# A change to a kernel

A Trainium2 kernel in raw Bass. Each change is traced through the code before it is run; then its result is given, and at the end why.

## The inputs

The reference program's inputs, by name, type and shape:

~~~text
x: float32 [3125, 128]
src: int32 [53125]
dst: int32 [53125]
edge_attr_32: float32 [53125, 32]
L0_gnn_W: float32 [128, 128]
L0_gnn_att: float32 [256]
L0_gnn_bias: float32 [128]
L1_gnn_Wq: float32 [128, 128]
L1_gnn_bq: float32 [128]
L1_gnn_Wk: float32 [128, 128]
L1_gnn_bk: float32 [128]
L1_gnn_Wv: float32 [128, 128]
L1_gnn_bv: float32 [128]
L1_gnn_We: float32 [32, 8]
L1_gnn_be: float32 [8]
L1_gnn_Wo: float32 [128, 128]
L1_gnn_bo: float32 [128]
L1_gnn_gamma: float32 [128]
L1_gnn_beta: float32 [128]
~~~

## The kernel

This version passes the check below. Parts that the changes do not touch are left out, as marked.

~~~python
from contextlib import ExitStack
import concourse.bass as bass
from concourse import mybir
F32 = mybir.dt.float32
BF16 = mybir.dt.bfloat16
I32 = mybir.dt.int32
ALU = mybir.AluOpType
ACT = mybir.ActivationFunctionType
AX = mybir.AxisListType
NODES, EDGES, F, ED, H = 3125, 53125, 128, 32, 8
DH = F // H
P = 128
BN = 125
BLOCKS = NODES // BN
TILES = -(-EDGES // P)
FULL = EDGES // P
REST = EDGES - FULL * P
GV = P // H
GROUPS = -(-(TILES + BLOCKS - 1) // GV)
VISITS = GROUPS * GV
UNROLL = 3
QV = 4
VP = 112
VK = VISITS // VP
GK = VP // GV
SLOT = DH + 2
W0 = F + H
W1 = 2 * F
ROW = 2 * P + 2
ATTR_C = 16
PAD_DST = 4000
BIG = float(2 ** 100)
# ... lines 33 to 39 stand in the diff
def gnn_kernel(nc, x, src, dst, edge_attr, w0, att, bias0, wq, bq, wk, bk, wv, bv, we, be, wo, bo, gamma,
               beta, out):
    ctx = ExitStack()
    def sb(name, shape, dt=F32):
        return ctx.enter_context(nc.sbuf_tensor(name, shape, dt))
    def sem(name):
        return ctx.enter_context(nc.semaphore(name))
    def wait(eng, s, value):
        if not isinstance(value, int) or value > 0:
            if isinstance(s, Signal):
                eng.wait_ge(s.s, s.base + value)
            else:
                eng.wait_ge(s, value)
    with ctx:
        edge_rows = nc.dram_tensor("edge_rows", (TILES + 1, ROW), I32, kind="Internal").ap()
        bias_rows = nc.dram_tensor("bias_rows", (TILES + 1, P * H), F32, kind="Internal").ap()
        attr_tail = nc.dram_tensor("attr_tail", (GROUPS * ATTR_C, ED), F32, kind="Internal").ap()
        table0 = nc.dram_tensor("table0", (NODES, W0), F32, kind="Internal").ap()
        table1 = nc.dram_tensor("table1", (NODES, W1), F32, kind="Internal").ap()
        xs = sb("xs", [BN, BLOCKS, F])
        hn = sb("hn", [BN, BLOCKS, F])
        h0b = sb("h0b", [P, VISITS * H])
        h0 = h0b[0:BN, 0:BLOCKS * W0].rearrange("p (b f) -> p b f", f=W0)
        ebias = h0b[:, 0:VISITS * H].rearrange("p (v h) -> p v h", h=H)
        nd = sb("nd", [BN, BLOCKS, 2 * H])
# ... lines 65 to 67 left out
        eb_nat = qe[:, 0:VISITS * H]
        q_sb = qe[0:BN, 0:BLOCKS * F].rearrange("p (b f) -> p b f", f=F)
        G = sb("G", [P, UNROLL, GV, W1])
        kv = G[0:BN, :, :, :].rearrange("p u v f -> p (u v f)")[:, 0:BLOCKS * W1].rearrange(
            "p (b f) -> p b f", f=W1)
        work = G[0:BN, :, :, :].rearrange("p u v f -> p (u v f)")[:, 0:BLOCKS * F].rearrange(
            "p (b f) -> p b f", f=F)
        work2 = G[0:BN, :, :, :].rearrange("p u v f -> p (u v f)")[:, BLOCKS * F:2 * BLOCKS * F].rearrange(
# ... lines 76 to 80 left out
        S = sb("S", [P, UNROLL, GV, BN])
        ST_ = sb("ST", [P, GV, P])
        ST = ST_[0:BN, :, :]
# ... lines 84 to 87 left out
        rows = sb("rows", [P, 2, VISITS])
        chain_pen = rows[0:H, :, :]
        offs = [rows[32 * k + 32:32 * k + 33, 0, :].bitcast(I32) for k in range(3)]
        def views(tensor, start, shapes):
            made, at = [], start
            for parts, shape, dt in shapes:
# ... lines 94 to 99 left out
                names = "abc"[:len(shape)]
                made.append(v.rearrange(f"p ({' '.join(names)}) -> p {' '.join(names)}", **dict(zip(names, shape)))
                            if len(shape) > 1 else v)
# ... lines 103 to 108 stand in the diff
        HT, Rep = views(ST_[:, :, :].rearrange("p v e -> p (v e)"), 0, (
            (P, (2, 3 * BN), F32), (VP, (GK, GV * H), F32)))
        nst_, rows_f = views(PV[:, :, :, :].rearrange("p v h k -> p (v h k)"), 0, (
            (BN, (6, BLOCKS * H), F32), (VP, (VK, ROW), F32)))
        nst = nst_.rearrange("p k (b h) -> p k b h", h=H)
        pen = sb("pen", [P, GROUPS, P + 1], BF16)
        pcur = sb("pcur", [P, UNROLL, P + 1], BF16)
        idx_all = sb("idx_all", [P, VISITS + UNROLL * GV], I32)
        idx_stage = sb("idx_stage", [P, UNROLL, GV], I32)
        lid = sb("lid", [P, VISITS])
        first_lid = sb("first_lid", [H, GROUPS])
# ... lines 120 to 126 left out
        D = sb("D", [H, UNROLL, 2, GV + 1])
# ... lines 128 to 161 left out
        Wqkv = sb("Wqkv", [P, 3 * F])
        Wo = sb("Wo", [P, F])
        WeBD = sb("WeBD", [P, QV, H])
        rowv = sb("rowv", [BN, 7, F])
        be_r = sb("be_r", [P, H])
        st = sb("st", [BN, 6, BLOCKS])
        bank = [ctx.enter_context(nc.psum_tensor(f"bank{i}", [P, 512], F32)) for i in range(8)]
        tp = bank[0:2]
        ex = bank[2:4]
        ms = bank[4:6]
        sT = bank[6]
        sm = bank[7]
        s_dst, s_x, s_w, s_pad, s_er, s_bz = (sem(n) for n in (
# ... lines 175 to 186 left out
        s_idx0 = sem("first_indices")
        s_watt, s_wps, s_wc = sem("att_blocks"), sem("weights_products"), sem("weights_ready")
        s_tab = [sem("table0_out"), sem("table1_out")]
# ... lines 190 to 197 stand in the diff
                         ps_ready=1, pT=1, pcols=1, pv_ready=4, mm_done=GV, acc_added=GV, df=2, r8_ready=1,
                         ohf_ready=1, al_mm=1, al_ready=1, rescaled=1, idx_staged=1, pcur_ready=1)
        loop_sem = {k: sem(k) for k in LOOP_SEMS}
        class Layer:
            def __init__(self, n):
                self.sem = {k: sem(f"{k}_{n}") for k in NODE_SEMS} | loop_sem
                self.base = {k: (n == 1) * GROUPS * v for k, v in LOOP_SEMS.items()}
            def __getitem__(self, k):
                return Signal(self.sem[k], self.base.get(k, 0))
        L = [Layer(0), Layer(1)]
        s_gath = [[sem(f"gathered_{u}_{j}") for j in range(GV // QV)] for u in range(UNROLL)]
        a_T, a_Te, a_mm, a_out = sem("attrT_ps"), sem("attrT"), sem("bias_mm"), sem("bias_sb")
        s_fin_on, s_fT, s_fTe, s_fo, s_fh = (sem(n) for n in ("mean_msgs", "msgsT_ps", "msgsT", "projected", "projected_used"))
        X1 = sem("x1_ready")
        NODE_SEMS = NODE_SEMS[:5]
        F_ = Layer("f")
        NPOOL = 16
# ... lines 215 to 220 stand in the diff
            with eng.Fori(1, (GROUPS - 1) // UNROLL) as i:
                for k in range(UNROLL):
                    step(UNROLL * i + (1 + k), (1 + k) % UNROLL, i + (1 + k) // UNROLL, True, True, True)
            for g in range(GROUPS, GROUPS + behind):
                step(g, g % UNROLL, g // UNROLL, False, g == GROUPS, True)
        @block.sync
        def _(sp):
# ... lines 228 to 245 left out
            sp.dma_start(xs[:, :, :], x.rearrange("(b p) f -> p b f", p=BN)).then_inc(s_x, 16)
            m = EDGES - 127 * TILES
            sp.dma_start(attr_tail[0:m, :], edge_attr[127 * TILES:EDGES, :]).then_inc(s_tail, 16)
# ... lines 249 to 252 left out
            sp.dma_start(bias_rows[TILES:TILES + 1, :], acc[0:1, :, :].rearrange("p b f -> p (b f)")[:, 0:P * H]).then_inc(s_bz, 16)
            table0_v = table0.rearrange("(b p) f -> p b f", p=BN)
            for n, (b0, nb) in enumerate(CHUNKS):
                wait(sp, L[0]["feat_out"], n + 1)
                sp.dma_start(table0_v[:, b0:b0 + nb, :], h0[:, b0:b0 + nb, :]).then_inc(s_tab[0], 16)
            sp.wait_ge(s_tail, 48)
            sp.wait_ge(s_penfree, -(-GROUPS // 3))
            def step(g, u, i, new, mid, old):
                wait(sp, a_T, g - UNROLL + 1)
                to = attr_in[:, u, :]
                for lo, hi in ((0, 112), (112, 127)):
                    sp.dma_start(to[lo:hi, :],
                                 bass.AP(tensor=edge_attr.tensor, offset=lo * TILES * ED + g * (ATTR_C * ED),
                                         ap=[[TILES * ED, hi - lo], [1, ATTR_C * ED]])).then_inc(s_attr[u], 16)
# ... lines 267 to 283 stand in the diff
            sp.wait_ge(s_er, 160)
            sp.wait_ge(s_bz, 16)
        @block.gpsimd
        def _(pool):
            n = [0]
            Rep4 = Rep.rearrange("p r (v h) -> p r v h", h=H)
            def then(ins):
                n[0] += 1
                ins.then_inc(s_pool, 1)
                pool.wait_ge(s_pool, n[0])
# ... lines 294 to 330 left out
            def gathers(n, table, w):
                s = L[n]
# ... lines 333 to 340 left out
                                bass.IndirectOffsetOnAxis(ap=idx_stage[:, u, v:v + 1], axis=0)
                            ).then_inc(s_gath[u][j], 16)
                run_groups(pool, step, behind=0)
# ... lines 344 to 359 stand in the diff
            for k in range(2):
                act.dma_start(attc[:, k:k + 1], att.rearrange("(t p a) -> t p a", p=P, a=1)[k]).then_inc(s_w, 16)
            for k, w in enumerate((wq, wk, wv)):
                act.dma_start(Wqkv[:, F * k:F * k + F], w).then_inc(s_w, 16)
            act.dma_start(Wo[:, :], wo).then_inc(s_w, 16)
            act.wait_ge(s_v, 5)
            for c in range(QV):
                act.dma_start(WeBD[ED * c:ED * c + ED, c, :], we).then_inc(s_w, 16)
            for k, b in enumerate((bias0, bq, bk, bv, bo, gamma, beta)):
                act.dma_start(rowv[:, k, :], b.rearrange("(a f) -> a f", a=1).to_broadcast([BN, F])).then_inc(s_w, 16)
            act.dma_start(be_r[:, :], be.rearrange("(a f) -> a f", a=1).to_broadcast([P, H])).then_inc(s_w, 16)
            act.wait_ge(s_vt, 2)
            act.activation(idx_all[:, 0:VISITS], tp[0][:, 0:VISITS], ACT.Copy).then_inc(s_vte, 1)
            act.activation(lid[:, :], tp[1][:, 0:VISITS], ACT.Copy).then_inc(s_vte, 1)
            act.wait_ge(s_vte, 2)
            act.activation(idx_stage[:, :, :].rearrange("p u v -> p (u v)"), idx_all[:, 0:UNROLL * GV], ACT.Copy).then_inc(s_idx0, 1)
            act.wait_ge(s_vt, 3)
            for k, w in enumerate((H * SLOT, F, 3 * 2 * H)):
                act.activation(offs[k], ex[0][0:1, 0:VISITS], ACT.Copy, scale=float(w)).then_inc(s_vte, 1)
            act.wait_ge(s_vt, 4)
            for k in range(2):
                to = chain_pen[:, k, :].rearrange("p (g v) -> p g v", v=GV)
                act.activation(to[:, :, ::-1] if k else to, bank[4 + k][0:H, 0:VISITS].rearrange("p (g v) -> p g v", v=GV),
# ... lines 383 to 412 stand in the diff
                wait(act, s_penfree, c - 1)
                act.activation(prod[:, c % 2, 0:ng * (P + 2)], ms[c % 2][:, 0:ng * (P + 2)], ACT.Copy,
                               scale=BIG).then_inc(s_pene, 1)
            def layer(n):
                s = L[n]
                pen_f = pen[:, :, :].rearrange("p g e -> p (g e)")
                def evac(g, j):
                    wait(act, s["t_done"], 4 * g + j + 1)
                    wait(act, s["expanded"], 4 * (g - 1) + j + 1)
                    act.activation((ST if n else ST_b)[:, QV * j:QV * j + QV, :],
                                   tp[j % 2][0:BN, :].rearrange("p (v e) -> p v e", v=QV), ACT.Copy).then_inc(s.sem["st_ready"], 1)
                def step(g, u, i, new, mid, old):
                    q = g - 1
                    k = 2 - n
                    if mid and n == 0:
                        wait(act, s["scoreT"], q + 1)
                        wait(act, s["dd_ready"], 2 * q)
                        act.activation(esT[:, :], sT[:, P:2 * P], ACT.Copy).then_inc(s.sem["esT_ready"], 1)
# ... lines 431 to 437 left out
                    if new:
                        if n == 0:
# ... lines 440 to 445 left out
                            act.activation(attrT[:, :], ex[1][:, :], ACT.Copy).then_inc(a_Te, 1)
# ... lines 447 to 450 left out
                    if new:
# ... lines 452 to 454 left out
                        act.activation(pcur[:, u, :], pen_f[:, bass.ds(g * (P + 1), P + 1)], ACT.Copy).then_inc(s.sem["pcur_ready"], 1)
                        for j in range(GV // QV):
                            act.wait_ge(s_gath[u][j], gathered(n, u, i))
                        act.activation(idx_stage[:, u, :], idx_all[:, bass.ds((g + UNROLL) * GV, GV)], ACT.Copy).then_inc(s.sem["idx_staged"], 1)
                    if mid:
                        wait(act, s["pT"], q + 1)
                        wait(act, s["mm_done"], GV * q)
                        act.activation(PV[:, :, :, DH:DH + k].rearrange("p v h k -> p (v h) k"),
                                       sT[:, 2 * P:(2 + k) * P].rearrange("p (k c) -> p c k", k=k), ACT.Copy).then_inc(s.sem["pcols"], 1)
                    if new and n == 0:
                        wait(act, a_mm, g + 1)
                        act.activation(eb_nat[:, bass.ds(g * (ATTR_C * H), ATTR_C * H)], sm[:, 256:256 + ATTR_C * H],
                                       ACT.Copy).then_inc(a_out, 1)
                run_groups(act, step)
            act.wait_ge(s_penfree, -(-GROUPS // 3))
# ... lines 470 to 487 stand in the diff
            t4 = TILES // QV
            pe.wait_ge(s_const, 2)
            pe.wait_ge(s_fl, 1)
            for w in range(2):
                for k in range(QV):
                    last = pe.matmul(bank[w][0:BLOCKS - 1, k:TILES:QV], FLB_[:, w * QV + k, :], ident[0:t4, 0:t4], start=True, stop=True)
            last.then_inc(s_flT, 1)
            pe.wait_ge(s_ge, 1)
            pe.matmul(bank[2][0:VP, 0:TILES], ones[0:BLOCKS - 1, 0:VP], ge[:, 1, :], start=True, stop=True).then_inc(s_diff, 1)
# ... lines 497 to 501 left out
            for k in range(VK):
                last = pe.transpose(tp[0][:, VP * k:VP * k + VP], rows_f[:, k, 0:P], iv)
            last.then_inc(s_vt, 1)
            pe.wait_ge(s_vlid, 1)
            for k in range(VK):
                last = pe.transpose(tp[1][:, VP * k:VP * k + VP], lid_v[:, k, :], iv)
            last.then_inc(s_vt, 1)
            for k in range(VK):
                last = pe.matmul(ex[0][0:1, VP * k:VP * k + VP], vstat[:, 5, k:k + 1], iv, start=True, stop=True)
            last.then_inc(s_vt, 1)
            for m in range(2):
                for k in range(VK):
                    last = pe.matmul(bank[4 + m][0:H, VP * k:VP * k + VP],
                                     chain_b[:, m, k, :], iv, start=True, stop=True)
            last.then_inc(s_vt, 1)
# ... lines 517 to 528 stand in the diff
                wait(pe, L[0]["feat_out"], n - 1)
                wait(pe, L[0]["feat_done"], n - 1)
                for k in range(nb):
                    last = pe.matmul(ex[n % 2][0:BN, k * (F + 2 * H):(k + 1) * (F + 2 * H)], HT[:, n % 2, k * BN:k * BN + BN],
                                     WA[:, :], start=True, stop=True)
                last.then_inc(L[0].sem["feat"], 1)
            pe.wait_ge(s_const, 3)
            pe.wait_ge(s_vte, 7)
            for c in range(-(-GROUPS // 3)):
                wait(pe, s_pene, c - 1)
                for g in range(3 * c, min(3 * c + 3, GROUPS)):
                    last = pe.matmul(ms[c % 2][:, (g % 3) * (P + 2):(g % 3 + 1) * (P + 2)],
                                     Rep[:, g % GK, :], rows_f[:, g // GK, P:ROW],
                                     start=True, stop=True)
                last.then_inc(s_pent, 1)
            def layer(n):
# ... lines 545 to 547 left out
                def one_hot_T(g, u, j):
                    wait(pe, s["S_ready"], 4 * g + j + 1)
                    wait(pe, s["st_ready"], 4 * g + j - 1)
                    for k in range(QV):
                        last = pe.transpose(tp[j % 2][0:BN, k * P:k * P + P], S[:, u, QV * j + k, :], ident[:, :])
                    last.then_inc(s.sem["t_done"], 1)
                def expand(g, j):
# ... lines 555 to 559 left out
                    for k in range(QV):
                        v = QV * j + k
                        off = pe.snap(regs[v], min_val=0, max_val=(BLOCKS - 1) * width)
                        if n:
                            last = pe.matmul(ex[j % 2][:, k * F:k * F + F], ST[:, v, :], nodes[:, bass.ds(off, F)], start=True, stop=True)
                            continue
                        for part in range(3):
                            last = pe.matmul(ex[0][:, v * 2 * H:(v + 1) * 2 * H], ST_b[:, v, :],
# ... lines 568 to 580 left out
                def step(g, u, i, new, mid, old):
# ... lines 582 to 609 left out
                    if mid:
# ... lines 611 to 615 left out
                        for k in range(2):
                            last = pe.matmul(sm[:, 64 + GV * k:64 + GV * k + GV], HselT[:, :, :].rearrange("p v h -> p (v h)"),
# ... lines 618 to 639 left out
                    if new and n == 0:
                        pe.wait_ge(s_attr[u], 48 * (i + 1))
                        wait(pe, a_Te, g)
                        for k in range(QV):
                            last = pe.transpose(ex[1][:, k * P:k * P + P], attr_in[:, u, k * P:k * P + P], ident[:, :])
                        last.then_inc(a_T, 1)
# ... lines 646 to 656 left out
                    if new and n == 0:
                        wait(pe, a_Te, g + 1)
                        wait(pe, a_out, g)
                        wait(pe, s["al_ready"], g)
                        for k in range(QV):
                            last = pe.matmul(sm[:, 256 + 32 * k:256 + 32 * k + 32], attrT[:, k * P:k * P + P],
                                             WeBD[:, :, :].rearrange("p c h -> p (c h)"), start=True, stop=True)
                        last.then_inc(a_mm, 1)
                run_groups(pe, step)
            pe.wait_ge(s_w, 19 * 16)
            wait(pe, L[0]["feat_done"], len(CHUNKS) + 1)
            layer(0)
            m = 0
            for n, (b0, nb) in enumerate(CHUNKS):
# ... lines 671 to 678 stand in the diff
            for h in range(H):
                wait(pe, s_ebe, h - 1)
                for k in range(VK):
                    pe.transpose(ms[h % 2][:, VP * k:VP * k + VP], bias_v[:, k, :, h], ident[0:VP, 0:VP]).then_inc(s_ebt, 1)
# ... lines 683 to 689 stand in the diff
                last.then_inc(s_fT, 1)
                pe.wait_ge(s_fTe, n + 1)
                wait(pe, s_fh, n - 1)
                for k in range(nb):
                    last = pe.matmul(ex[n % 2][0:BN, k * F:k * F + F], HT[:, n % 2, k * BN:k * BN + BN], Wo[:, :],
                                     start=True, stop=True)
                last.then_inc(s_fo, 1)
        @block.vector
        def _(ve):
            n_v = [0]
            def then(ins):
                n_v[0] += 1
                ins.then_inc(s_v, 1)
                ve.wait_ge(s_v, n_v[0])
            regs = [ve.alloc_register(f"ve_off{k}") for k in range(GV)]
            then(ve.memset(WeBD[:, :, :], 0.0))
            ve.memset(idx_all[:, VISITS:], 0).then_inc(s_v, 1)
            ve.memset(D[:, :, :, :], LOW).then_inc(s_v, 1)
# ... lines 708 to 724 left out
            ve.scalar_tensor_tensor(ge[:, 1, :], bank[0][0:BLOCKS - 1, 0:TILES], thr_col[0:BLOCKS - 1, :], ge[:, 0, :],
                                    op0=ALU.is_lt, op1=ALU.mult).then_inc(s_ge, 1)
# ... lines 727 to 730 left out
            then(ve.tensor_tensor_scan(vend[:, :], vtmp[:, 0, :], bank[2][0:VP, 0:TILES], 0.0, ALU.add, ALU.add))
            for k in range(VK):
                then(ve.scalar_tensor_tensor(vtmp[:, 1, :], vend[:, :], vcol[:, k:k + 1], vend[:, :], op0=ALU.is_le, op1=ALU.mult))
                ve.tensor_reduce(vstat[:, 1, k:k + 1], vtmp[:, 1, :], AX.X, ALU.max).then_inc(s_v, 1)
                n_v[0] += 1
                then(ve.tensor_scalar(vtmp[:, 0, :], vend[:, :], vcol[:, k:k + 1], None, op0=ALU.is_le))
                then(ve.tensor_reduce(vstat[:, 0, k:k + 1], vtmp[:, 0, :], AX.X, ALU.add))
            ve.tensor_copy(tidx[:, :], vstat[:, 0, :]).then_inc(s_tidx, 1)
            ve.wait_ge(s_w, 19 * 16)
            ve.wait_ge(s_const, 3)
            for k in range(2):
                ve.tensor_scalar(attblk[:, k * H:k * H + H], headmask[:, :], attc[:, k:k + 1], None, op0=ALU.mult).then_inc(s_v, 1)
            n_v[0] += 2
            ve.wait_ge(s_v, n_v[0])
            ve.sem_inc(s_watt, 1)
# ... lines 746 to 773 stand in the diff
            then(ve.tensor_tensor(cmpb[:, :, :], rows_f[:, :, P + 1:P + 2].to_broadcast([VP, VK, BLOCKS - 1]),
                                  thr_row[0:VP, :].unsqueeze(1).to_broadcast([VP, VK, BLOCKS - 1]), ALU.is_ge))
            then(ve.tensor_reduce(vstat[:, 2, :], cmpb[:, :, :], AX.X, ALU.add))
            then(ve.tensor_tensor(vstat[:, 3, :], vcol[:, :], vstat[:, 1, :], ALU.subtract))
            then(ve.tensor_tensor(vstat[:, 4, :], vstat[:, 3, :], vstat[:, 2, :], ALU.add))
            then(ve.tensor_scalar(vstat[:, 5, :], vstat[:, 4, :], float(BLOCKS - 1), None, op0=ALU.min))
            then(ve.tensor_scalar(vstat[:, 6, :], vstat[:, 5, :], float(BN), None, op0=ALU.mult))
            then(ve.tensor_tensor(vstat[:, 7, :], rows_f[:, :, P], rows_f[:, :, 2 * P], ALU.subtract))
            then(ve.tensor_tensor(vstat[:, 8, :], rows_f[:, :, P + 1], rows_f[:, :, 2 * P + 1], ALU.subtract))
            ve.tensor_copy(chain_b[:, :, :, :].rearrange("p m k h -> p (m k) h"),
                           vstat[:, 7:9, :].rearrange("p m k -> p (m k)").unsqueeze(2).to_broadcast([VP, 2 * VK, H])
                           ).then_inc(s_v, 1)
            n_v[0] += 1
            then(ve.tensor_tensor(lid_v[:, :, :], rows_f[:, :, P + 1:2 * P + 1],
# ... lines 788 to 794 stand in the diff
            ve.scalar_tensor_tensor(nd[:, :, H:2 * H], nst[:, 0, :, :], SLOPE, nst[:, 0, :, :], op0=ALU.mult,
                                    op1=ALU.max).then_inc(s_v, 1)
            n_v[0] += 1
            ve.wait_ge(s_v, n_v[0])
            then(ve.tensor_copy(nd3[:, :, 0, :], nd[:, :, :]))
            then(ve.tensor_tensor(nd[:, :, :], nd[:, :, :], nd3[:, :, 0, :], ALU.subtract))
            then(ve.tensor_copy(nd3[:, :, 1, :], nd[:, :, :]))
            then(ve.tensor_tensor(nd[:, :, :], nd[:, :, :], nd3[:, :, 1, :], ALU.subtract))
            ve.tensor_copy(nd3[:, :, 2, :], nd[:, :, :]).then_inc(L[0].sem["feat_done"], 1)
            for c in range(-(-GROUPS // 3)):
                ng = min(3, GROUPS - 3 * c)
                ve.wait_ge(s_pene, c + 1)
                d = prod[:, c % 2, 0:ng * (P + 2)].rearrange("p (g e) -> p g e", g=ng)
                ve.tensor_tensor(pen[:, 3 * c:3 * c + ng, :], d[:, :, 0:P + 1], d[:, :, 1:P + 2], ALU.subtract).then_inc(s_penfree, 1)
            ve.wait_ge(s_penfree, -(-GROUPS // 3))
            ve.wait_ge(s_vte, 8)
            ve.wait_ge(s_bz, 16)
            def layer(n):
# ... lines 813 to 1044 left out
                    qk_sum(3)
                    add(15)
                    scores()
# ... lines 1048 to 1097 stand in the diff
_OUTS = [((3125, 128), 'float32')]
def kernel(**inputs):
    import numpy as _np
# ... lines 1101 to 1109 left out
    for i, (shape, dtype) in enumerate(_OUTS):
# ... lines 1111 to 1114 left out
    got = tuple(r.results[0][f"out_{i}_dram"] for i in range(len(_OUTS)))
    return got[0]
~~~

## The check

Each version is built for the chip and then run in the instruction-level simulator with its race detector on. The run must end, and the outputs must be finite and agree with the reference within bounds. A version can fail by a data race, a semaphore race, a deadlock, NaN or inf, wrong values, a read of memory that it has not written, or a refusal by the build. The simulator fills memory that was never written with NaN and refuses most reads of bytes that still belong to an earlier tile.

## Change 1, to the kernel above

~~~diff
--- before.py
+++ after.py
@@ -33,7 +33,7 @@
 LOW = -BIG
 SLOPE = 0.2
 CHUNKS = [(s, min(3, BLOCKS - s)) for s in range(0, BLOCKS, 3)]
-LN_CHUNK = 5
+FEAT_BANKS = 4
 class Signal:
     def __init__(self, s, base):
         self.s, self.base = s, base
@@ -103,6 +103,7 @@
                 at += size
             return made
         S_flat = S[:, :, :, :].rearrange("p k v n -> p (k v n)")
+        work3 = S_flat[0:BN, 0:BLOCKS * F].rearrange("p (b f) -> p b f", f=F)
         dst_nat, ge, vend, vtmp, lid_v, FLB_, cmpb, iota_i = views(S_flat, 0, (
             (TILES // QV, (QV * P,), I32), (BLOCKS - 1, (2, TILES), F32), (VP, (TILES,), F32), (VP, (2, TILES), F32),
             (VP, (VK, P), F32), (TILES // QV, (2 * QV, BLOCKS - 1), F32), (VP, (VK, BLOCKS - 1), F32), (P, (P,), I32)))
@@ -190,8 +191,11 @@
         s_ebout, s_ebin, s_ebt, s_ebe = sem("bias_rows_out"), sem("bias_rows_in"), sem("bias_transposed"), sem("bias_copied")
         s_ebfin = sem("bias_complete")
         s_out = sem("out_written")
+        s_xb, s_self, s_hp, s_kvb, s_hrelu, s_xbeta, s_hbo, s_norm, s_res = (sem(n) for n in (
+            "x_plus_bias0", "loop_sums", "loop_messages", "keys_values_complete", "h_rectified", "x_plus_beta", "h_plus_bo",
+            "normalised", "result"))
         s_go = sem("quarters_gathered")
-        NODE_SEMS = ("xc", "sq", "var", "std", "hn", "hT_ps", "hT", "feat", "feat_out", "feat_done")
+        NODE_SEMS = ("xc", "sq", "var", "std", "hn", "hT_ps", "hT", "feat", "feat_out", "feat_done", "kv_copied")
         LOOP_SEMS = dict(S_ready=4, t_done=4, st_ready=4, expanded=4, qk_done=0, score_parts=1, scores_ready=1,
                          es_ready=1, scoreT=1, esT_ready=1, smax_ready=1, edge_scans=2, rh_ready=1, hop1=1, x_done=1,
                          carry=1, u_done=1, hop2=1, cc_mul=1, cc_done=1, f_done=1, m_done=1, dd_ready=2, p_ready=1,
@@ -215,6 +219,8 @@
         block = ctx.enter_context(nc.Block())
         def gathered(n, u, i):
             return 16 * QV * (i + 1 + n * len(range(u, GROUPS, UNROLL)))
+        def feat_bank(b):
+            return (ex + ms)[b % FEAT_BANKS]
         def run_groups(eng, step, behind=2):
             for g in range(UNROLL + 1):
                 step(g, g % UNROLL, g // UNROLL, True, g > 0, g > 1)
@@ -267,17 +273,18 @@
                 sp.dma_start(to[127:128, :], bass.AP(tensor=attr_tail.tensor, offset=g * (ATTR_C * ED),
                                                      ap=[[ATTR_C * ED, 1], [1, ATTR_C * ED]])).then_inc(s_attr[u], 16)
             run_groups(sp, step, behind=0)
-            sp.wait_ge(s_ebfin, 1)
+            sp.wait_ge(a_out, GROUPS)
             sp.dma_start(bias_rows.rearrange("t c -> (t c)")[0:P * TILES * H].rearrange("(p c) -> p c", p=P),
                          eb_nat[:, 0:TILES * H]).then_inc(s_ebout, 16)
             table1_v = table1.rearrange("(b p) f -> p b f", p=BN)
             for n, (b0, nb) in enumerate(CHUNKS):
-                wait(sp, L[1]["feat_out"], b0 + nb)
+                wait(sp, s_kvb, n + 1)
                 sp.dma_start(table1_v[:, b0:b0 + nb, :], kv[:, b0:b0 + nb, :]).then_inc(s_tab[1], 16)
-            sp.wait_ge(s_out, 1)
             out_v = out.rearrange("(b p) f -> p b f", p=BN)
-            sp.dma_start(out_v, work[:, :, :]).then_inc(s_out, 16)
-            sp.wait_ge(s_out, 17)
+            for n, (b0, nb) in enumerate(CHUNKS):
+                sp.wait_ge(s_res, n + 1)
+                sp.dma_start(out_v[:, b0:b0 + nb, :], work[:, b0:b0 + nb, :]).then_inc(s_out, 16)
+            sp.wait_ge(s_out, 16 * len(CHUNKS))
             sp.wait_ge(s_tab[0], 16 * len(CHUNKS))
             sp.wait_ge(s_tab[1], 16 * len(CHUNKS))
             sp.wait_ge(s_ebout, 16)
@@ -344,16 +351,37 @@
             pool.wait_ge(s_idx0, 1)
             pool.wait_ge(s_tab[0], 16 * len(CHUNKS))
             gathers(0, table0, W0)
+            pool.wait_ge(s_w, 19 * 16)
+            pool.tensor_tensor(xs[:, :, :], xs[:, :, :], rowv[:, 0, :].unsqueeze(1).to_broadcast([BN, BLOCKS, F]), ALU.add).then_inc(s_xb, 1)
             pool.wait_ge(s_ebout, 16)
             pool.wait_ge(s_bz, 16)
             wait(pool, L[0]["pv_ready"], 4 * GROUPS)
             for k in range(VK):
                 pool.indirect_dma_start(bias_v[:, k, :, :].rearrange("p e h -> p (e h)"), None, bias_rows,
                                         bass.IndirectOffsetOnAxis(ap=tidx[:, k:k + 1], axis=0)).then_inc(s_ebin, 16)
+            pool.wait_ge(s_self, 1)
+            for b0, nb in CHUNKS:
+                b = slice(b0, b0 + nb)
+                pool.tensor_tensor(hn[:, b, :].rearrange("p b (h d) -> p b h d", d=DH),
+                                   h0[:, b, 0:F].rearrange("p b (h d) -> p b h d", d=DH),
+                                   nst[:, 2, b, :].unsqueeze(3).to_broadcast([BN, nb, H, DH]), ALU.mult).then_inc(s_hp, 1)
+            for b0, nb in CHUNKS:
+                wait(pool, L[1]["kv_copied"], b0 + nb)
+                pool.tensor_tensor(kv[:, b0:b0 + nb, :], kv[:, b0:b0 + nb, :],
+                                   rowv[:, 2:4, :].rearrange("p k f -> p (k f)").unsqueeze(1).to_broadcast([BN, nb, 2 * F]),
+                                   ALU.add).then_inc(s_kvb, 1)
             pool.wait_ge(s_tab[1], 16 * len(CHUNKS))
             pool.wait_ge(s_ebt, VK * H)
             pool.wait_ge(s_idx0, 2)
             gathers(1, table1, W1)
+            pool.wait_ge(s_hrelu, 1)
+            pool.tensor_tensor(hn[:, :, :], hn[:, :, :], rowv[:, 4, :].unsqueeze(1).to_broadcast([BN, BLOCKS, F]), ALU.add).then_inc(s_hbo, 1)
+            pool.tensor_tensor(xs[:, :, :], xs[:, :, :], rowv[:, 6, :].unsqueeze(1).to_broadcast([BN, BLOCKS, F]), ALU.add).then_inc(s_xbeta, 1)
+            pool.wait_ge(s_xbeta, 1)
+            for n, (b0, nb) in enumerate(CHUNKS):
+                b = slice(b0, b0 + nb)
+                pool.wait_ge(s_norm, n + 1)
+                pool.tensor_tensor(work[:, b, :], work[:, b, :], xs[:, b, :], ALU.add).then_inc(s_res, 1)
         @block.scalar
         def _(act):
             act.dma_start(w0n[:, :], w0).then_inc(s_w, 16)
@@ -383,30 +411,42 @@
                                ACT.Copy, scale=BIG).then_inc(s_vte, 1)
             act.wait_ge(s_vt, 5)
             act.activation(first_lid[:, :], sm[0:H, 256:256 + GROUPS], ACT.Copy).then_inc(s_vte, 1)
-            def square(s, source):
-                for c in range(BLOCKS // LN_CHUNK):
-                    b = slice(LN_CHUNK * c, LN_CHUNK * c + LN_CHUNK)
-                    wait(act, s["xc"], c + 1)
-                    act.activation(work2[:, b, :], source[:, b, :], ACT.Square).then_inc(s.sem["sq"], 1)
-                wait(act, s["var"], 1)
-                act.activation(st[:, 3, :], st[:, 2, :], ACT.Sqrt).then_inc(s.sem["std"], 1)
-            square(L[0], hn)
+            def deviations(s, c, source, scrap):
+                wait(act, s["xc"], c + 1)
+                b0, nb = CHUNKS[c]
+                for b in range(b0, b0 + nb):
+                    last = act.activation(scrap[:, b, :], source[:, b, :], ACT.Square, bias=st[:, 1, b:b + 1],
+                                          accum_out=st[:, 2, b:b + 1])
+                last.then_inc(s.sem["sq"], 1)
+            def root(s, c):
+                wait(act, s["var"], c + 1)
+                b0, nb = CHUNKS[c]
+                act.activation(st[:, 4, b0:b0 + nb], st[:, 3, b0:b0 + nb], ACT.Sqrt).then_inc(s.sem["std"], 1)
+            def transposed(s, n, used, count, rectify=True):
+                wait(act, s["hT_ps"], n + 1)
+                wait(act, used, count)
+                nb = CHUNKS[n][1]
+                act.activation(HT[:, n % 2, 0:nb * BN], tp[n % 2][:, 0:nb * BN], ACT.Relu if rectify else ACT.Copy).then_inc(s.sem["hT"], 1)
+            def features0(n):
+                b0, nb = CHUNKS[n]
+                if n == 0:
+                    wait(act, s_wc, 2)
+                wait(act, L[0]["feat"], n + 1)
+                got = ex[n % 2][0:BN, 0:nb * (F + 2 * H)].rearrange("p (b f) -> p b f", b=nb)
+                act.activation(h0[:, b0:b0 + nb, :], got[:, :, 0:W0], ACT.Copy).then_inc(L[0].sem["feat_out"], 1)
+                act.activation(nd[:, b0:b0 + nb, 0:H], got[:, :, W0:W0 + H], ACT.Copy).then_inc(L[0].sem["feat_done"], 1)
             act.wait_ge(s_wps, 2)
             act.activation(WA[:, 0:F], sm[:, 0:F], ACT.Copy).then_inc(s_wc, 1)
             act.activation(WA[:, F:F + 2 * H], sm[:, F:F + 2 * H], ACT.Copy).then_inc(s_wc, 1)
-            def transposed(s, n, nb, used, count):
-                wait(act, s["hT_ps"], n + 1)
-                wait(act, used, count)
-                act.activation(HT[:, n % 2, 0:nb * BN], tp[n % 2][:, 0:nb * BN], ACT.Copy).then_inc(s.sem["hT"], 1)
-            for n, (b0, nb) in enumerate(CHUNKS):
-                transposed(L[0], n, nb, L[0]["feat"], n - 1)
-                wait(act, L[0]["feat"], n + 1)
-                act.activation(h0[:, b0:b0 + nb, :],
-                               ex[n % 2][0:BN, 0:nb * (F + 2 * H)].rearrange("p (b f) -> p b f", b=nb)[:, :, 0:W0],
-                               ACT.Copy).then_inc(L[0].sem["feat_out"], 1)
-                act.activation(nd[:, b0:b0 + nb, 0:H],
-                               ex[n % 2][0:BN, 0:nb * (F + 2 * H)].rearrange("p (b f) -> p b f", b=nb)[:, :, W0:W0 + H],
-                               ACT.Copy).then_inc(L[0].sem["feat_done"], 1)
+            for k in range(len(CHUNKS) + 3):
+                if k < len(CHUNKS):
+                    deviations(L[0], k, xs, work2)
+                if 0 <= k - 1 < len(CHUNKS):
+                    root(L[0], k - 1)
+                if 0 <= k - 2 < len(CHUNKS):
+                    transposed(L[0], k - 2, L[0]["feat"], k - 3)
+                if 0 <= k - 3:
+                    features0(k - 3)
             for c in range(-(-GROUPS // 3)):
                 ng = min(3, GROUPS - 3 * c)
                 act.wait_ge(s_pent, c + 1)
@@ -470,18 +510,37 @@
             layer(0)
             wait(act, L[0]["idx_staged"], GROUPS)
             act.activation(idx_stage[:, :, :].rearrange("p u v -> p (u v)"), idx_all[:, 0:UNROLL * GV], ACT.Copy).then_inc(s_idx0, 1)
-            square(L[1], hn)
-            for n, (b0, nb) in enumerate(CHUNKS):
-                transposed(L[1], n, nb, L[1]["feat_done"], CHUNKS[n - 1][0] if n else 0)
+            for k in range(len(CHUNKS) + 3):
+                if k < len(CHUNKS):
+                    deviations(L[1], k, xs, work3)
+                if 0 <= k - 1 < len(CHUNKS):
+                    root(L[1], k - 1)
+                if 0 <= k - 2 < len(CHUNKS):
+                    transposed(L[1], k - 2, L[1]["feat_done"], CHUNKS[k - 3][0] if k > 2 else 0)
+                if 0 <= k - 3:
+                    b0, nb = CHUNKS[k - 3]
+                    for b in range(b0, b0 + nb):
+                        wait(act, L[1]["feat_done"], b + 1)
+                        act.activation(kv[:, b, :], feat_bank(b)[0:BN, F:3 * F], ACT.Copy).then_inc(L[1].sem["kv_copied"], 1)
+            act.activation(hn[:, :, :], hn[:, :, :], ACT.Relu).then_inc(s_hrelu, 1)
             for h in range(H):
                 act.wait_ge(s_ebt, VK * (h + 1))
-                act.activation(ebias[:, :, h], ms[h % 2][:, 0:VISITS], ACT.Copy).then_inc(s_ebe, 1)
+                act.activation(ebias[:, :, h], ms[h % 2][:, 0:VISITS], ACT.Identity, bias=be_r[:, h:h + 1]).then_inc(s_ebe, 1)
             layer(1)
-            for n, (b0, nb) in enumerate(CHUNKS):
+            def msgs_transposed(n):
                 act.wait_ge(s_fT, n + 1)
                 wait(act, s_fo, n - 1)
+                nb = CHUNKS[n][1]
                 act.activation(HT[:, n % 2, 0:nb * BN], tp[n % 2][:, 0:nb * BN], ACT.Copy).then_inc(s_fTe, 1)
-            square(F_, work)
+            msgs_transposed(0)
+            msgs_transposed(1)
+            for k in range(len(CHUNKS) + 1):
+                if k + 2 < len(CHUNKS):
+                    msgs_transposed(k + 2)
+                if k < len(CHUNKS):
+                    deviations(F_, k, hn, work3)
+                if k:
+                    root(F_, k - 1)
         @block.tensor
         def _(pe):
             regs = [pe.alloc_register(f"pe_off{k}") for k in range(GV)]
@@ -517,12 +576,13 @@
             pe.wait_ge(s_vte, 2)
             pe.matmul(sm[0:H, 256:256 + GROUPS], E0[:, :], lid[:, 0:VISITS:GV], start=True, stop=True).then_inc(s_vt, 1)
             def transposes(s, n, b0, nb):
-                wait(pe, s["hn"], (b0 + nb - 1) // LN_CHUNK + 1)
+                wait(pe, s["hn"], n + 1)
                 wait(pe, s["hT"], n - 1)
                 for k in range(nb):
                     last = pe.transpose(tp[n % 2][:, k * BN:k * BN + BN], hn[:, b0 + k, :], ident[0:BN, 0:BN])
                 last.then_inc(s.sem["hT_ps"], 1)
             pe.wait_ge(s_vte, 5)
+            wait(pe, s_wc, 2)
             for n, (b0, nb) in enumerate(CHUNKS):
                 transposes(L[0], n, b0, nb)
                 wait(pe, L[0]["hT"], n + 1)
@@ -671,8 +731,8 @@
                 transposes(L[1], n, b0, nb)
                 wait(pe, L[1]["hT"], n + 1)
                 for k in range(nb):
-                    wait(pe, L[1]["feat_out"], m - 1)
-                    pe.matmul(ex[m % 2][0:BN, 0:3 * F], HT[:, n % 2, k * BN:k * BN + BN], Wqkv[:, :],
+                    wait(pe, L[1]["feat_out"], m - FEAT_BANKS + 1)
+                    pe.matmul(feat_bank(m)[0:BN, 0:3 * F], HT[:, n % 2, k * BN:k * BN + BN], Wqkv[:, :],
                               start=True, stop=True).then_inc(L[1].sem["feat_done"], 1)
                     m += 1
             pe.wait_ge(s_ebin, 16 * VK)
@@ -683,7 +743,7 @@
             wait(pe, L[1]["feat_out"], BLOCKS)
             layer(1)
             for n, (b0, nb) in enumerate(CHUNKS):
-                pe.wait_ge(s_fin_on, 1)
+                pe.wait_ge(s_fin_on, n + 1)
                 wait(pe, s_fTe, n - 1)
                 for k in range(nb):
                     last = pe.transpose(tp[n % 2][:, k * BN:k * BN + BN], work2[:, b0 + k, :], ident[0:BN, 0:BN])
@@ -746,28 +806,22 @@
             then(ve.tensor_reduce(Hsel[:, :], ident[:, :].rearrange("p (v h) -> p h v", h=H), AX.X, ALU.add))
             then(ve.tensor_scalar(Wqkv[:, 0:F], Wqkv[:, 0:F], DH ** -0.5, None, op0=ALU.mult))
             then(ve.tensor_scalar(rowv[:, 1, :], rowv[:, 1, :], DH ** -0.5, None, op0=ALU.mult))
-            def layernorm(s, source, to, relu):
-                for c in range(BLOCKS // LN_CHUNK):
-                    b = slice(LN_CHUNK * c, LN_CHUNK * c + LN_CHUNK)
-                    then(ve.tensor_reduce(st[:, 0, b], source[:, b, :], AX.X, ALU.add))
-                    then(ve.tensor_scalar(st[:, 1, b], st[:, 0, b], 1.0 / F, None, op0=ALU.mult))
-                    ve.tensor_tensor(to[:, b, :], source[:, b, :], st[:, 1, b].unsqueeze(2).to_broadcast([BN, LN_CHUNK, F]),
-                                     ALU.subtract).then_inc(s.sem["xc"], 1)
-                for c in range(BLOCKS // LN_CHUNK):
-                    b = slice(LN_CHUNK * c, LN_CHUNK * c + LN_CHUNK)
-                    wait(ve, s["sq"], c + 1)
-                    then(ve.tensor_reduce(st[:, 0, b], work2[:, b, :], AX.X, ALU.add))
-                ve.tensor_scalar(st[:, 2, :], st[:, 0, :], 1.0 / F, 1e-5, op0=ALU.mult, op1=ALU.add).then_inc(s.sem["var"], 1)
-                wait(ve, s["std"], 1)
-                then(ve.reciprocal(st[:, 4, :], st[:, 3, :]))
-                for c in range(BLOCKS // LN_CHUNK):
-                    b = slice(LN_CHUNK * c, LN_CHUNK * c + LN_CHUNK)
-                    r = st[:, 4, b].unsqueeze(2).to_broadcast([BN, LN_CHUNK, F])
-                    if relu:
-                        ve.scalar_tensor_tensor(to[:, b, :], to[:, b, :], 0.0, r, op0=ALU.max, op1=ALU.mult).then_inc(s.sem["hn"], 1)
-                    else:
-                        ve.tensor_tensor(to[:, b, :], to[:, b, :], r, ALU.mult).then_inc(s.sem["hn"], 1)
-                wait(ve, s["hn"], BLOCKS // LN_CHUNK)
+            def sums_of(s, c, source):
+                b = slice(CHUNKS[c][0], sum(CHUNKS[c]))
+                then(ve.tensor_reduce(st[:, 0, b], source[:, b, :], AX.X, ALU.add))
+                ve.tensor_scalar(st[:, 1, b], st[:, 0, b], -1.0 / F, None, op0=ALU.mult).then_inc(s.sem["xc"], 1)
+            def variance(s, c):
+                b = slice(CHUNKS[c][0], sum(CHUNKS[c]))
+                wait(ve, s["sq"], c + 1)
+                ve.tensor_scalar(st[:, 3, b], st[:, 2, b], 1.0 / F, 1e-5, op0=ALU.mult, op1=ALU.add).then_inc(s.sem["var"], 1)
+            def normalise(s, c, source, to):
+                b0, nb = CHUNKS[c]
+                wait(ve, s["std"], c + 1)
+                then(ve.reciprocal(st[:, 5, b0:b0 + nb], st[:, 4, b0:b0 + nb]))
+                for b in range(b0, b0 + nb):
+                    last = ve.tensor_scalar(to[:, b, :], source[:, b, :], st[:, 1, b:b + 1], st[:, 5, b:b + 1],
+                                            op0=ALU.add, op1=ALU.mult)
+                last.then_inc(s.sem["hn"], 1)
             ve.wait_ge(s_rows, 16 * VK)
             ve.tensor_copy(rows_f[:, :, :], rows_i[:, :, :]).then_inc(s_rowsf, 1)
             ve.wait_ge(s_rowsf, 1)
@@ -788,7 +842,13 @@
                                   vstat[:, 6, :].unsqueeze(2).to_broadcast([VP, VK, P]), ALU.subtract))
             ve.sem_inc(s_vlid, 1)
             ve.wait_ge(s_x, 16)
-            layernorm(L[0], xs, hn, True)
+            for k in range(len(CHUNKS) + 2):
+                if k < len(CHUNKS):
+                    sums_of(L[0], k, xs)
+                if 0 <= k - 1 < len(CHUNKS):
+                    variance(L[0], k - 1)
+                if 0 <= k - 2:
+                    normalise(L[0], k - 2, xs, hn)
             wait(ve, L[0]["feat_out"], len(CHUNKS))
             wait(ve, L[0]["feat_done"], len(CHUNKS))
             then(ve.tensor_tensor(nst[:, 0, :, :], h0[:, :, F:W0], nd[:, :, 0:H], ALU.add))
@@ -1048,50 +1108,65 @@
                 run_groups(ve, step)
                 wait(ve, s["acc_added"], GV * GROUPS)
             layer(0)
-            ve.wait_ge(a_out, GROUPS)
-            v3 = eb_nat[:, 0:TILES * H].rearrange("p (c h) -> p c h", h=H)
-            ve.tensor_tensor(v3, v3, be_r[:, :].unsqueeze(1).to_broadcast([P, TILES, H]), ALU.add).then_inc(s_ebfin, 1)
             accs = acc[:, :, :].rearrange("p b (h k) -> p b h k", h=H)
             lsum, pself = accs[:, :, :, DH], accs[:, :, :, DH + 1]
-            def bh(t):
-                return t.unsqueeze(3).to_broadcast([BN, BLOCKS, H, DH])
             def flat(t):
                 return t.rearrange("p b (h d) -> p b h d", d=DH)
             accm = accs[:, :, :, 0:DH]
             then(ve.tensor_tensor(nst[:, 0, :, :], lsum, pself, ALU.add))
             then(ve.tensor_scalar(nst[:, 1, :, :], nst[:, 0, :, :], 0.0, None, op0=ALU.is_equal))
-            then(ve.tensor_tensor(nst[:, 2, :, :], nst[:, 1, :, :], pself, ALU.add))
+            ve.tensor_tensor(nst[:, 2, :, :], nst[:, 1, :, :], pself, ALU.add).then_inc(s_self, 1)
             then(ve.tensor_tensor(nst[:, 3, :, :], nst[:, 1, :, :], nst[:, 0, :, :], ALU.add))
             then(ve.reciprocal(nst[:, 4, :, :], nst[:, 3, :, :]))
-            then(ve.tensor_tensor(flat(work), flat(h0[:, :, 0:F]), bh(nst[:, 2, :, :]), ALU.mult))
-            then(ve.tensor_tensor(flat(work), flat(work), accm, ALU.add))
-            then(ve.tensor_tensor(flat(work), flat(work), bh(nst[:, 4, :, :]), ALU.mult))
-            then(ve.tensor_tensor(work, work, xs[:, :, :], ALU.add))
-            then(ve.tensor_tensor(xs[:, :, :], work, rowv[:, 0, :].unsqueeze(1).to_broadcast([BN, BLOCKS, F]), ALU.add))
+            ve.wait_ge(s_xb, 1)
+            ve.wait_ge(s_ebout, 16)
+            for k in range(len(CHUNKS) + 4):
+                if k < len(CHUNKS):
+                    b0, nb = CHUNKS[k]
+                    b = slice(b0, b0 + nb)
+                    ve.wait_ge(s_hp, k + 1)
+                    then(ve.tensor_tensor(flat(hn[:, b, :]), flat(hn[:, b, :]), accm[:, b, :, :], ALU.add))
+                    then(ve.tensor_tensor(flat(hn[:, b, :]), flat(hn[:, b, :]), nst[:, 4, b, :].unsqueeze(3).to_broadcast([BN, nb, H, DH]), ALU.mult))
+                    then(ve.tensor_tensor(xs[:, b, :], hn[:, b, :], xs[:, b, :], ALU.add))
+                    sums_of(L[1], k, xs)
+                if 0 <= k - 1 < len(CHUNKS):
+                    variance(L[1], k - 1)
+                if 0 <= k - 2 < len(CHUNKS):
+                    normalise(L[1], k - 2, xs, hn)
+                if 0 <= k - 4:
+                    b0, nb = CHUNKS[k - 4]
+                    for b in range(b0, b0 + nb):
+                        wait(ve, L[1]["kv_copied"], b + 1)
+                        ve.tensor_tensor(q_sb[:, b, :], feat_bank(b)[0:BN, 0:F], rowv[:, 1, :], ALU.add).then_inc(L[1].sem["feat_out"], 1)
+            then(ve.memset(D[:, :, :, :], LOW))
             then(ve.memset(acc[:, :, :], 0.0))
-            then(ve.memset(D[:, :, :, :], LOW))
-            layernorm(L[1], xs, hn, True)
-            ve.wait_ge(s_ebout, 16)
-            for b in range(BLOCKS):
-                wait(ve, L[1]["feat_done"], b + 1)
-                then(ve.tensor_tensor(q_sb[:, b, :], ex[b % 2][0:BN, 0:F], rowv[:, 1, :], ALU.add))
-                ve.tensor_tensor(kv[:, b, :], ex[b % 2][0:BN, F:3 * F], rowv[:, 2:4, :].rearrange("p k f -> p (k f)"),
-                                 ALU.add).then_inc(L[1].sem["feat_out"], 1)
             ve.wait_ge(s_ebe, H)
             layer(1)
             then(ve.tensor_scalar(nst[:, 0, :, :], lsum, 1e-8, None, op0=ALU.add))
             then(ve.reciprocal(nst[:, 1, :, :], nst[:, 0, :, :]))
-            ve.tensor_tensor(flat(work2), accm, bh(nst[:, 1, :, :]), ALU.mult).then_inc(s_fin_on, 1)
-            then(ve.tensor_tensor(hn[:, :, :], hn[:, :, :], rowv[:, 4, :].unsqueeze(1).to_broadcast([BN, BLOCKS, F]), ALU.add))
-            for n, (b0, nb) in enumerate(CHUNKS):
-                ve.wait_ge(s_fo, n + 1)
-                ve.tensor_tensor(hn[:, b0:b0 + nb, :], ex[n % 2][0:BN, 0:nb * F].rearrange("p (b f) -> p b f", b=nb),
-                                 hn[:, b0:b0 + nb, :], ALU.add).then_inc(s_fh, 1)
-            ve.wait_ge(s_fh, len(CHUNKS))
-            layernorm(F_, hn, work, False)
-            then(ve.tensor_tensor(work, work, rowv[:, 5, :].unsqueeze(1).to_broadcast([BN, BLOCKS, F]), ALU.mult))
-            then(ve.tensor_tensor(work, work, rowv[:, 6, :].unsqueeze(1).to_broadcast([BN, BLOCKS, F]), ALU.add))
-            ve.tensor_tensor(work, work, xs[:, :, :], ALU.add).then_inc(s_out, 1)
+            for b0, nb in CHUNKS:
+                b = slice(b0, b0 + nb)
+                ve.tensor_tensor(flat(work2[:, b, :]), accm[:, b, :, :], nst[:, 1, b, :].unsqueeze(3).to_broadcast([BN, nb, H, DH]),
+                                 ALU.mult).then_inc(s_fin_on, 1)
+            ve.wait_ge(s_hbo, 1)
+            for k in range(len(CHUNKS) + 2):
+                if k < len(CHUNKS):
+                    b0, nb = CHUNKS[k]
+                    b = slice(b0, b0 + nb)
+                    ve.wait_ge(s_fo, k + 1)
+                    ve.tensor_tensor(hn[:, b, :], ex[k % 2][0:BN, 0:nb * F].rearrange("p (b f) -> p b f", b=nb),
+                                     hn[:, b, :], ALU.add).then_inc(s_fh, 1)
+                    ve.wait_ge(s_fh, k + 1)
+                    sums_of(F_, k, hn)
+                if 0 <= k - 1 < len(CHUNKS):
+                    variance(F_, k - 1)
+                if 0 <= k - 2:
+                    b0, nb = CHUNKS[k - 2]
+                    b = slice(b0, b0 + nb)
+                    normalise(F_, k - 2, hn, work)
+                    wait(ve, F_["hn"], k - 1)
+                    ve.tensor_tensor(work[:, b, :], work[:, b, :], rowv[:, 5, :].unsqueeze(1).to_broadcast([BN, nb, F]),
+                                     ALU.mult).then_inc(s_norm, 1)
 _INS = ['x', 'src', 'dst', 'edge_attr_32', 'L0_gnn_W', 'L0_gnn_att', 'L0_gnn_bias', 'L1_gnn_Wq', 'L1_gnn_bq',
         'L1_gnn_Wk', 'L1_gnn_bk', 'L1_gnn_Wv', 'L1_gnn_bv', 'L1_gnn_We', 'L1_gnn_be', 'L1_gnn_Wo', 'L1_gnn_bo',
         'L1_gnn_gamma', 'L1_gnn_beta']
~~~

### Trace

1. Hunks in order.
 - Constants: `LN_CHUNK` goes, `FEAT_BANKS = 4` comes.
 - `work3`, an alias over `S_flat`.
 - New semaphores (`s_xb`, `s_self`, `s_hp`, `s_kvb`, `s_hrelu`, `s_hbo`, `s_xbeta`, `s_norm`, `s_res`) and `kv_copied`.
 - `feat_bank(b)` = `(ex + ms)[b % 4]`, so banks 2, 3, 4, 5.
 - sync: waits `a_out`; table1 waits `s_kvb`; output goes by chunk.
 - gpsimd: adds on `xs`, `hn`, `kv`, `work`.
 - scalar: `deviations`/`root`/`transposed` pipelines for both layers and the tail; kv copies; `ebias` with `be_r` as bias.
 - tensor: waits `hn` at n+1, waits `s_wc`; layer-1 features go to four banks with `feat_out` at m - 3; messages by chunk.
 - vector: `sums_of`/`variance`/`normalise`; q-add from `feat_bank`; chunked tail.

2. Numbers. TILES = 416, BLOCKS = 25, GROUPS = 28, VISITS = 448, VK = 4. `CHUNKS` has 9 entries, starts 0, 3, ..., 24, the last with nb = 1.

3. Aliases and scratch. Does `deviations(L[1], k, xs, work3)` overwrite S while layer 0 still reads it? Vector passes `wait(ve, s["acc_added"], GV * GROUPS)` before its first layer-1 `xc`, and scalar waits `xc`, so the layer-0 message work is over. `q_sb` shares `qe` with `eb_nat`; `ve.wait_ge(s_ebout, 16)` precedes the q-adds. `work3` needs 3200 elements of S's 3*16*125 = 6000 per partition, so it fits. Where `bias_v` lies is left out and is not guessed at.

4. Does layer 0 deadlock? Scalar at k does deviations k, root k-1, `transposed` k-2, features k-3. First trips: vector gives `xc` 1 at k=0, `var` 1 at k=1, and at k=2 waits `std` 1, which scalar gives at its k=1 after `xc` 2 from vector's k=1. `hn` 1 lets PE transpose chunk 0; scalar at k=2 fills HT. PE's feature matmul for chunk n waits `feat_out` n-1, given by scalar at k = n+1. `WA` is written before this scalar loop and PE has `wait(pe, s_wc, 2)`. Closed.

5. Does layer 1 deadlock? Vector at k=4 issues sums 4, variance 3, normalise 2 and only then waits `kv_copied` for blocks 0 to 2. Scalar copies those at k=3, after `transposed(1)`; its needs there are `xc` 4, `hT_ps` 2 and `feat_done` 1..3, none requiring vector's k=4 q-adds (m = 0..3 ask `feat_out` ≤ 0). Block 4 asks `feat_out` 1, which vector gives at k=4 after `std` 3 from scalar's k=3. In the middle, k=7, scalar copies chunk 4 (blocks 12 to 14); block 14 needs `feat_out` 11, block 10, in chunk 3, which vector adds at its k=7 after `std` 6 from scalar's k=6. No cycle.

6. Reuse among the feature banks. Matmul m waits `feat_out` ≥ m-3, so blocks 0..m-4 are complete; `feat_out` comes from the q-add, which itself waits `kv_copied` b+1. Both readers of block m-4 are finished. Among features the ring is sound.

7. Who uses `ms` next on PE? After the feature loop the text is contiguous: the hunk ends with `pe.wait_ge(s_ebin, 16 * VK)`, and the next printed lines are

 `for h in range(H):` / `wait(pe, s_ebe, h - 1)` / `pe.transpose(ms[h % 2][:, VP * k:VP * k + VP], ...)`.

 At h=0 the target is `ms[0]`, bank 4, and `s_ebe` is asked for -1, so no wait is emitted. At h=1 the target is `ms[1]`, bank 5, asked for 0, again none. Bank 4 last held block 22 (22 % 4 = 2), bank 5 block 23 (23 % 4 = 3). The old code kept features in `ex`, so these banks were free.

8. Can something else order those reads before the transposes? Last feature trip, m=24: `feat_out` ≥ 21, meaning blocks 0..20 only. The `hT` 9 wait: scalar at k=10 runs `transposed(L[1], 8, ...)` first and only afterwards copies blocks 21, 22, 23. So HT for chunk 8 is ready before the copy of block 22 starts. `s_ebin` comes from gathers issued before gpsimd waits `s_self`; it depends on `s_ebout` and `pv_ready`, not on layer-1 features. `wait(pe, L[1]["feat_out"], BLOCKS)` stands after the bias transposes, too late.

9. The overlap. PE finishes block 24 into bank 2 and starts writing bank 4, columns 0..447 over all 128 partitions. Scalar may still be reading `feat_bank(22)[0:BN, F:3 * F]` in bank 4, and vector reads `feat_bank(22)[0:BN, 0:F]` only after `kv_copied` 23. Same bank, same quadrants, same bytes. The Trainium skill's PSUM page states that a TensorE write and another engine's access to one bank and quadrant raise a collision and must be guarded by semaphore. Bank 5 with block 23 is the same case.

10. Does the schedule hide it? Once `hT` 9 is there and block 20 is added, PE has one 384-column matmul before the transposes, while scalar still owes copies 21 to 23 and vector the q-adds 21 to 24. The window is wide, and no edge closes it.

11. Remaining places, briefly. gpsimd operands are `xs`, `hn`, `kv`, `work`, `rowv`, `h0` and `nst`, all SBUF, so no PSUM access. `s_hrelu` follows all of scalar's kv copies, and every PE transpose of `hn` precedes `hT` 9, so the in-place Relu does not disturb them. Adding `be_r` to padded visits gives finite scores; the masking lines are left out. In the tail, `normalise` reads `st` 5 after `then`, the gamma multiply waits `F_["hn"]`, and gpsimd waits `s_norm` and `s_xbeta`; that closes. Output chunks wait `s_res` n+1, and gpsimd elementwise completions count up in order.

12. Weighing. The pipelines neither deadlock nor lose a value as traced. The one fault is that widening the feature ring into `ms` left the bias transposes without a wait on `feat_out` for blocks 22 and 23. The detector should meet an unordered PE write against scalar and vector reads of banks 4 and 5. Wrong values would be a consequence of the same race, reported later.

Verdict before the run: it fails with a data race (chance of passing: 6 in 100).

### Result

The version failed with a data race.

~~~text
PsumBankConflict: PSUM bank conflict (core 0): PE WRITE(bank4) and the earlier Activation READ(bank4) both use PSUM bank 4, partitions 0-31, and nothing orders them: the earlier instruction is Activation instruction #532 and engine PE is only synchronized with Activation instructions through #530.
Prior Instruction I-1900 : ACT Activation wait:S[feat_done_1]>=23 out=[dt.float32@G_set+5632:[[12288, 125], [1, 256]]] in=[dt.float32@bank4_set+128:[[512, 125], [1, 256]], 0, 1, 0] func=ActivationFunctionType.Copy  update:S[kv_copied_1]++1
Current Instruction I-5769 :  PE Matmult wait:S[bias_rows_in]>=64 out=[dt.float32@bank4_set:[[512, 128], [1, 112]]] in=[dt.float32@ident_set:[[128, 112], [1, 112]], dt.float32@G_set+8192:[[12288, 112], [8, 128]]] start_tensor_calc=True stop_tensor_calc=True is_transpose=True tile_size=(128, 128) tile_position=(0, 0)  update:S[bias_transposed]++1
~~~

## Trying a fix

Steps 7 to 9 found it: Activation #532, gated by `feat_done_1>=23`, copies block 22 from bank 4; #530, the last one ordered, fits block 20. The repair moves `wait(pe, L[1]["feat_out"], BLOCKS)` before the bias transposes, covering both readers, and bank 5 too.

~~~diff
--- before.py
+++ after.py
@@ -736,4 +736,5 @@
                               start=True, stop=True).then_inc(L[1].sem["feat_done"], 1)
                     m += 1
+            wait(pe, L[1]["feat_out"], BLOCKS)
             pe.wait_ge(s_ebin, 16 * VK)
             for h in range(H):
@@ -741,5 +742,4 @@
                 for k in range(VK):
                     pe.transpose(ms[h % 2][:, VP * k:VP * k + VP], bias_v[:, k, :, h], ident[0:VP, 0:VP]).then_inc(s_ebt, 1)
-            wait(pe, L[1]["feat_out"], BLOCKS)
             layer(1)
             for n, (b0, nb) in enumerate(CHUNKS):
~~~

`feat_out` 25 follows every q-add, and each q-add follows the `kv_copied` of its block, so no reader of banks 4 and 5 remains. Neither engine needs `s_ebt` before those steps, so no cycle appears. `layer(1)` on PE still follows the wait. The remaining risk is a second fault in layer 1 or the chunked tail, partly resting on left-out lines. Chance of passing: 83 in 100.

The patched version passed the check.

The run confirms that the moved wait closes the fault with no deadlock; nothing was run on a chip. It is a cure. Bank 4 needs only `feat_out` 23 and bank 5 only 24, so waiting for 25 gives up an overlap with block 24. The cause errs in "fits block 20": #530 is `transposed(L[1], 8, ...)`, and #531 is block 21's copy.

## Why change 1 failed

Two engines in one PSUM bank and quadrant must be ordered, whichever columns they touch. The rule is in the Trainium skill's PSUM page, which reports an error and wrong data on trn2, so an overlap would go wrong on a chip too (not run). Before the change the features stayed in `ex`, banks 2 and 3, so the bias transposes wrote banks that no feature reader used.

The trace in hindsight. The forecast was right. Steps 7 and 8 decided it: step 7 names the banks, and step 8 shows that no earlier wait covers their last blocks. Step 5 leaves `var` 3 out of scalar's needs at k=3; vector gives it at its own k=3, before any q-add, so no cycle follows. Step 10 is false as a certainty in "scalar still owes copies 21 to 23": scalar owes them when `hT` 9 arrives, but block 20's q-add may come later, and these copies may be done by then, since their matmuls ask only for `feat_out` 18 to 20. The wide window is therefore a timing guess. The missing edge does not depend on it. Step 9's "same bytes" holds for the transposes of one h together, not for the reported pair: that write covers columns 0 to 111, and the copy reads from column 128. Step 3 left `bias_v` open; the message puts it at `G_set+8192`, past the 6400 elements of `kv`. Step 11 leaned on left-out masking lines for the padded visits. The trace named no second fault, and the patched version bears that out in the simulator.

To carry over. When a ring of PSUM banks is widened into banks that a later phase uses, take the last block in each borrowed bank and check that the next access to the bank is ordered after all of that block's readers on other engines; the ring's own lagging wait alone leaves the last few blocks uncovered.
